# A change to a kernel

A Trainium2 kernel in raw Bass. Each change is traced through the code before it is run; then its result is given, and at the end why.

## The inputs

From the reference program:

~~~python
kernel_name = 'mk_vit_tower_d1_tok_img256_03ee64'
~~~

The reference program's inputs, by name, type and shape:

~~~text
x: float32 [4, 256, 56, 56]
L0_tok_w1: float32 [768, 256]
L0_tok_b1: float32 [768]
L0_tok_w2: float32 [256, 256]
L0_tok_b2: float32 [256]
L0_tok_pos_emb: float32 [7, 7]
L0_attn_qkv_w: float32 [256, 768]
L0_attn_qkv_b: float32 [768]
L0_attn_proj_w: float32 [256, 256]
L0_attn_proj_b: float32 [256]
L0_attn_rpb_table: float32 [127, 8]
L0_ffn_attention_mask: float32 [8, 1, 1, 4096]
L0_ffn_wr: float32 [256, 1]
L0_ffn_br: float32 [1]
L0_ffn_w1: float32 [256, 1024]
L0_ffn_b1: float32 [1024]
L0_ffn_w2: float32 [1024, 256]
L0_ffn_b2: float32 [256]
~~~

## The kernel

This version passes the check below. Parts that the changes do not touch are left out, as marked.

~~~python
from contextlib import ExitStack
import concourse.bass as bass
from concourse import mybir
ALU = mybir.AluOpType
ACT = mybir.ActivationFunctionType
AX = mybir.AxisListType
F32 = mybir.dt.float32
F32R = mybir.dt.float32r
B = 4
C = 256
CT = C // 128
SIDE = 56
N = SIDE * SIDE
NH = 8
DH = C // NH
WS = 4
GROUP = SIDE // 2 * WS
UNIT = 2 * GROUP
UNITS = B * N // UNIT
HALFROW = SIDE // 2
CH = 448
CHUNKS = B * N // CH
PER_IMAGE = N // CH
QT = 112
NQ = CH // QT
G = 2
HG = NH // G
FIRST = 64
KT = 1 + (N - FIRST) // 128
SLOTS = 5
STACK = 3 * DH
# ... lines 32 to 36 left out
EPS = 1e-5
def view(dram, offset, dims):
    return bass.AP(dram.tensor, offset, dims)
def setup_tables(nc, d):
    with ExitStack() as ctx:
        sb = lambda n, s, t=F32: ctx.enter_context(nc.sbuf_tensor(n, s, t))
        sem = lambda n: ctx.enter_context(nc.semaphore(n))
# ... lines 44 to 46 left out
        corner = sb("corner", [128, NH, 128])
# ... lines 48 to 59 left out
        def _(sp):
# ... lines 61 to 65 left out
            for v in range(4):
                for r in range(WS):
                    for p in range(WS):
                        src = view(d.pos_emb, (WS - 1 - r) * 7 + WS - 1 - p, [[0, 7], [7, WS], [1, WS]])
                        dst = table(v, (r * HALFROW + p) * GROUP,
# ... lines 71 to 83 left out
            for v in (2, 3):
                for r in range(WS):
                    for a, b in ((26, 24), (24, 26)):
                        dst = table(v, (r * HALFROW + a) * GROUP + b, [[GROUP, 2], [HALFROW, WS], [1, 2]])
# ... lines 88 to 123 left out
def window_attention(nc, d):
    with ExitStack() as ctx:
        sb = lambda n, s, t=F32: ctx.enter_context(nc.sbuf_tensor(n, s, t))
        ps = lambda n, s: ctx.enter_context(nc.psum_tensor(n, s, F32))
        sem = lambda n: ctx.enter_context(nc.semaphore(n))
# ... lines 129 to 132 left out
        ones = sb("ones", [GROUP, DH])
# ... lines 134 to 139 left out
        prob = [sb(f"prob{i}", [GROUP, NH, GROUP]) for i in range(2)]
# ... lines 141 to 147 left out
        consts_in, id_zero, id_set, ones_set, odd_in = (
            sem("consts_in"), sem("id_zero"), sem("id_set"), sem("ones_set"), sem("odd_in"))
# ... lines 150 to 160 left out
        def _(sp):
# ... lines 162 to 170 left out
            def pair(m, last_row):
# ... lines 172 to 175 left out
            def store(m, u):
                sp.wait_ge(o_kept, 4 * m + 2 * u + 2)
                sp.dma_start(d.a1[2 * m + u], oT[u][:, :, :]).then_inc(o_out[u], 16)
# ... lines 179 to 214 left out
        def _(pe):
# ... lines 216 to 218 left out
            def project(n, u):
                pe.wait_ge(x_in[u], 8 * (n - u) + 16)
                for job in range(2 * CT):
# ... lines 222 to 225 left out
                    for c in range(CT):
                        mm = nc.tensor.matmul(ps_q[:, job % 2, 0:UNIT], w[:, c, job * 128:(job + 1) * 128],
                                              xT[u][:, c, :], start=(c == 0), stop=(c == CT - 1))
                    mm.then_inc(qkv_ready, 1)
                for half in range(2):
                    pe.wait_ge(qk_kept, 2 * CT * n + 2 * CT - 1 + half)
                    for c in range(CT):
                        x = xT[u][:, c, half * GROUP:(half + 1) * GROUP]
                        mm = nc.tensor.matmul(ps_q[0:GROUP, half, 0:C], x, w[:, c, 2 * C:3 * C],
                                              start=(c == 0), stop=(c == CT - 1))
                    mm.then_inc(qkv_ready, 1)
            def scores(n, u, half):
                k = 2 * n + half
                pe.wait_ge(logit_ready, k)
                pe.wait_ge(qk_kept, 2 * CT * (n + 1))
                for c in range(CT):
                    for j in range(4):
                        rows = slice(32 * j, 32 * j + 32)
                        q = qk[u][rows, c, half * GROUP:(half + 1) * GROUP]
                        kk = qk[u][rows, CT + c, half * GROUP:(half + 1) * GROUP]
                        mm = nc.tensor.matmul(ps_s[:, j, c * GROUP:(c + 1) * GROUP], q, kk, start=True, stop=True)
                mm.then_inc(s_ready, 1)
            def weighted(n, u, half):
# ... lines 249 to 251 left out
                for h in range(NH):
                    mm = nc.tensor.transpose(ps_t[0:GROUP, h // 4, (h % 4) * GROUP:(h % 4 + 1) * GROUP],
# ... lines 254 to 262 left out
                for c in range(CT):
                    for j in range(4):
                        mm = nc.tensor.matmul(ps_t[32 * j:32 * j + 32, 0, (CT + c) * GROUP:(CT + c + 1) * GROUP],
                                              ones[:, :], probT[half][:, 2 * j + c, :], start=True, stop=True)
                mm.then_inc(o_ready, 1)
            def unit(n, u, more):
# ... lines 269 to 272 left out
                if more:
                    scores(n + 1, 1 - u, 0)
                weighted(n, u, 1)
            project(0, 0)
            scores(0, 0, 0)
            with pe.Fori(0, UNITS // 2 - 1) as m:
# ... lines 279 to 283 left out
        def _(dve):
            dve.wait_ge(consts_in, 16 * (3 + 2 * CT))
            def logits(n, u, half):
# ... lines 287 to 292 left out
                nc.vector.scalar_tensor_tensor(
                    out=logit[half][:, :, :].rearrange("p (j c) k -> p j (c k)", j=4),
                    in0=ps_s[:, :, 0:2 * GROUP], scalar=SCALE,
                    in1=table, op0=ALU.mult, op1=ALU.add).then_inc(logit_ready, 1)
                dve.wait_ge(logit_ready, k + 1)
                nc.vector.tensor_reduce(top[half][:, :], logit[half][:, :, :], AX.X, ALU.max).then_inc(top_ready, 1)
            def keep_v(n, u):
                for half in range(2):
                    dve.wait_ge(qkv_ready, JOBS * n + 2 * CT + 1 + half)
                    nc.vector.tensor_tensor(v[u][:, half, :], ps_q[0:GROUP, half, 0:C], bias_v[:, :],
                                            ALU.add).then_inc(v_kept, 1)
            def outputs(n, u, half):
# ... lines 305 to 311 left out
                dst = oT[u][:, :, :].rearrange("p c (r h k) -> p c h r k", r=WS, h=2)[:, :, half]
                for c in range(CT):
                    ins = nc.vector.tensor_tensor(
                        dst[:, c], ps_t[:, 0, c * GROUP:(c + 1) * GROUP].rearrange("p (r k) -> p r k", r=WS),
                        rden[:, c, :].rearrange("p (r k) -> p r k", r=WS), ALU.mult)
# ... lines 317 to 327 left out
            with dve.Fori(0, UNITS // 2 - 1) as m:
# ... lines 329 to 333 left out
        def _(act):
            act.wait_ge(consts_in, 16 * (3 + 2 * CT))
# ... lines 336 to 341 left out
            def exps(n, half):
                k = 2 * n + half
                act.wait_ge(shifted, k + 1)
                nc.scalar.activation(prob[half][:, :, :], logit[half][:, :, :], ACT.Exp).then_inc(prob_ready, 1)
# ... lines 346 to 360 left out
            with act.Fori(0, UNITS // 2 - 1) as m:
# ... lines 362 to 365 left out
def project_qkv(nc, d):
    with ExitStack() as ctx:
        sb = lambda n, s, t=F32: ctx.enter_context(nc.sbuf_tensor(n, s, t))
        ps = lambda n, s: ctx.enter_context(nc.psum_tensor(n, s, F32))
        sem = lambda n: ctx.enter_context(nc.semaphore(n))
        w_out = sb("w_out", [128, CT, C])
        w = sb("w_qkv2", [128, CT, 3 * C])
        bias_out = sb("bias_out", [QT, NQ, C])
        bias_v = sb("bias_v2", [QT, NQ, C])
        bias_col = sb("bias_col2", [128, 2 * CT])
        ident = sb("ident2", [128, 128])
        minus_half = sb("minus_half", [QT, NQ])
# ... lines 378 to 384 stand in the diff
        xnT = sb("xnT", [128, CT, CH])
        full = [sb(f"full{i}", [128, CH]) for i in range(2)]
        hi = [sb(f"hi{i}", [128, CH], F32R) for i in range(2)]
        lo = [sb(f"lo{i}", [128, CH], F32R) for i in range(2)]
        v = sb("v_rows", [QT, NQ, C])
        ps_h = ps("ps_h", [128, 2, 512])
# ... lines 391 to 393 left out
        consts_in, id_zero, id_set, half_set = sem("consts_in2"), sem("id_zero2"), sem("id_set2"), sem("half_set")
        a_in = [sem(f"a_in{i}") for i in range(2)]
        h_ready, h_kept, h_out = sem("h_ready"), sem("h_kept"), sem("h_out")
        stats_ready, mv_ready, veps_ready, rstd_ready, xn_ready = (
            sem("stats_ready"), sem("mv_ready"), sem("veps_ready"), sem("rstd_ready"), sem("xn_ready"))
        xT_ready, xT_kept, q_ready, full_ready, hi_ready, lo_ready, parts_out = (
            sem("xT_ready"), sem("xT_kept"), sem("q_ready"), sem("full_ready"), sem("hi_ready"), sem("lo_ready"),
# ... lines 401 to 407 stand in the diff
        def _(sp):
            sp.dma_start(w_out[:, :, :], d.w_tok_out.rearrange("(t p) n -> p t n", p=128)).then_inc(consts_in, 16)
            sp.dma_start(w[:, :, :], d.w_qkv.rearrange("(t p) n -> p t n", p=128)).then_inc(consts_in, 16)
            sp.dma_start(bias_col[:, :], d.b_qkv[0:2 * C].rearrange("(t p) -> p t", p=128),
                         allow_slow_non_contiguous=True).then_inc(consts_in, 16)
            sp.dma_start(bias_out[:, :, :], view(d.b_tok_out, 0, [[0, QT], [0, NQ], [1, C]])).then_inc(consts_in, 16)
            sp.dma_start(bias_v[:, :, :], view(d.b_qkv, 2 * C, [[0, QT], [0, NQ], [1, C]])).then_inc(consts_in, 16)
# ... lines 415 to 417 left out
            def stores(m):
                sp.wait_ge(h_kept, 2 * m + 2)
                sp.dma_start(d.h1[m], h1[:, :, :]).then_inc(h_out, 16)
# ... lines 421 to 429 left out
            with sp.Fori(0, CHUNKS // 2 - 1) as m2:
# ... lines 431 to 442 left out
        def _(pool):
            nc.gpsimd.memset(ident[:, :], 0.0).then_inc(id_zero, 1)
            pool.wait_ge(id_zero, 1)
            nc.gpsimd.affine_select(out=ident[:, :], in_=ident[:, :], compare_op=ALU.not_equal, fill=1.0, base=0,
                                    pattern=[[-1, 128]], channel_multiplier=1).then_inc(id_set, 1)
            nc.gpsimd.memset(minus_half[:, :], -0.5).then_inc(half_set, 1)
            pool.wait_ge(half_set, 1)
            def root(m):
                pool.wait_ge(veps_ready, m + 1)
                nc.gpsimd.tensor_tensor(rstd[:, :], veps[:, :], minus_half[:, :], ALU.pow).then_inc(rstd_ready, 1)
            def low(m, job):
                pool.wait_ge(hi_ready, QK * m + job + 1)
                pool.wait_ge(parts_out[job % 2], 32 * (QK // 2 * m + job // 2))
                nc.gpsimd.tensor_tensor(lo[job % 2][:, :], full[job % 2][:, :], hi[job % 2][:, :].bitcast(F32),
                                        ALU.subtract).then_inc(lo_ready, 1)
            root(0)
            with pool.Fori(0, CHUNKS - 1) as m:
# ... lines 460 to 465 left out
        def _(pe):
            pe.wait_ge(consts_in, 16 * 5)
            pe.wait_ge(id_set, 1)
            def hidden(m, i):
                pe.wait_ge(a_in[i], 16 * (m - i) + 32)
                pe.wait_ge(h_kept, 2 * m)
                for r in range(NQ):
                    for c in range(CT):
                        mm = nc.tensor.matmul(ps_h[0:QT, r // 2, (r % 2) * C:(r % 2 + 1) * C],
                                              aT[i][:, r // 2, c, (r % 2) * QT:(r % 2 + 1) * QT], w_out[:, c, :],
                                              start=(c == 0), stop=(c == CT - 1))
                    if r % 2:
                        mm.then_inc(h_ready, 1)
            def turn(m):
                pe.wait_ge(xn_ready, NQ * (m + 1))
                pe.wait_ge(xT_kept, CT * m)
                for c in range(CT):
                    for r in range(NQ):
                        mm = nc.tensor.transpose(ps_x[:, c, r * QT:(r + 1) * QT], xn[:, r, c * 128:(c + 1) * 128],
                                                 ident[0:QT, 0:QT])
                    mm.then_inc(xT_ready, 1)
            def project(m):
                pe.wait_ge(xT_kept, CT * (m + 1))
                for job in range(QK):
                    pe.wait_ge(full_ready, QK * m + job - job % 2)
                    for c in range(CT):
                        mm = nc.tensor.matmul(ps_q[:, job % 2, 0:CH], w[:, c, job * 128:(job + 1) * 128],
                                              xnT[:, c, :], start=(c == 0), stop=(c == CT - 1))
                    mm.then_inc(q_ready, 1)
                pe.wait_ge(v_kept, 2 * m)
                for r in range(NQ):
                    for c in range(CT):
                        mm = nc.tensor.matmul(ps_v[0:QT, r // 2, (r % 2) * C:(r % 2 + 1) * C],
                                              xnT[:, c, r * QT:(r + 1) * QT], w[:, c, 2 * C:3 * C],
                                              start=(c == 0), stop=(c == CT - 1))
                    if r % 2:
                        mm.then_inc(v_ready, 1)
# ... lines 503 to 507 left out
            with pe.Fori(0, CHUNKS // 2 - 1) as m2:
# ... lines 509 to 514 left out
        def _(dve):
            dve.wait_ge(consts_in, 16 * 5)
            def norm(m):
                dve.wait_ge(h_out, 16 * m)
                for a in range(2):
                    dve.wait_ge(h_ready, 2 * m + a + 1)
                    nc.vector.tensor_tensor(h1[:, 2 * a:2 * a + 2, :].rearrange("p r c -> p (r c)"), ps_h[0:QT, a, :],
                                            bias_out[:, 0:2, :].rearrange("p r c -> p (r c)"),
                                            ALU.add).then_inc(h_kept, 1)
# ... lines 524 to 539 stand in the diff
                    dve.wait_ge(q_ready, QK * m + job + 1)
                    dve.wait_ge(lo_ready, QK * m + job - job % 2)
                    if job < CT:
                        nc.vector.tensor_scalar(full[job % 2][:, :], ps_q[:, job % 2, 0:CH], bias_col[:, job:job + 1],
                                                SCALE, ALU.add, ALU.mult).then_inc(full_ready, 1)
                    else:
                        nc.vector.tensor_scalar(full[job % 2][:, :], ps_q[:, job % 2, 0:CH], bias_col[:, job:job + 1],
                                                None, ALU.add).then_inc(full_ready, 1)
                dve.wait_ge(v_out, 16 * m)
                for a in range(2):
                    dve.wait_ge(v_ready, 2 * m + a + 1)
                    nc.vector.tensor_tensor(v[:, 2 * a:2 * a + 2, :].rearrange("p r c -> p (r c)"), ps_v[0:QT, a, :],
                                            bias_v[:, 0:2, :].rearrange("p r c -> p (r c)"),
                                            ALU.add).then_inc(v_kept, 1)
            norm(0)
            with dve.Fori(0, CHUNKS - 1) as m:
# ... lines 556 to 559 left out
        def _(act):
            def keep_xT(m):
                act.wait_ge(v_ready, 2 * m)
                for c in range(CT):
                    act.wait_ge(xT_ready, CT * m + c + 1)
                    nc.scalar.activation(xnT[:, c, :], ps_x[:, c, 0:CH], ACT.Copy).then_inc(xT_kept, 1)
# ... lines 566 to 572 left out
            with act.Fori(0, CHUNKS - 1) as m:
# ... lines 574 to 576 left out
def full_attention(nc, d):
    with ExitStack() as ctx:
        sb = lambda n, s, t=F32: ctx.enter_context(nc.sbuf_tensor(n, s, t))
        ps = lambda n, s: ctx.enter_context(nc.psum_tensor(n, s, F32))
        sem = lambda n: ctx.enter_context(nc.semaphore(n))
        keys = [sb(f"keys{g}", [STACK + 1, HG, N], F32R) for g in range(G)]
        queries = [sb(f"queries{g}", [STACK + 1, HG, CH], F32R) for g in range(G)]
        values = [sb(f"values{g}", [128, KT, HG * DH]) for g in range(G)]
        corner = [sb(f"corner{g}", [128, 2, HG, 2 * QT], F32R) for g in range(G)]
# ... lines 586 to 592 stand in the diff
        rden = sb("rden3", [128, CH])
        out = [sb(f"out{i}", [128, CH]) for i in range(G)]
        ps_s = ps("ps_s3", [128, 2, 2, 512])
        ps_m = ps("ps_m", [128, 2, 512])
        ps_o = ps("ps_o", [128, 512])
        ps_d = ps("ps_d", [128, 512])
        s_ready, exp_done, tile_used = sem("s_ready3"), sem("exp_done"), sem("tile_used")
        m_ready, m_used = sem("m_ready"), sem("m_used")
        id_zero, id_set, idr_set, ones_set, row_set = (
            sem("id_zero3"), sem("id_set3"), sem("idr_set"), sem("ones_set3"), sem("row_set"))
        k_in, q_in = [sem(f"k_in{g}") for g in range(G)], [sem(f"q_in{g}") for g in range(G)]
        shift_ready, rows_ready, rows_kept, shift_in = (
            sem("shift_ready"), sem("rows_ready"), sem("rows_kept"), sem("shift_in"))
        tops_ready, den_ready, out_ready, out_out = sem("tops_ready"), sem("den_ready"), sem("out_ready"), [sem(f"out_out{g}") for g in range(G)]
        credits = sem("credits")
        HALVES = G * CHUNKS
        PAIRS = 2 * KT
        MAXES = HG * NQ * PER_IMAGE
        AHEAD = 2
        TILE_CREDIT = SLOTS - 1
        with nc.Block() as first:
            @first.vector
            def _(dve):
# ... lines 616 to 620 left out
                for g in range(G):
                    nc.vector.memset(keys[g][STACK:STACK + 1, :, :].bitcast(F32), 1.0).then_inc(credits, 1)
                dve.wait_ge(credits, G)
        block = ctx.enter_context(nc.Block())
        def keys_of(t):
            return (0, FIRST) if t == 0 else (FIRST + 128 * (t - 1), 128)
        @block.sync
        def _(sp):
            def scored(n, g):
                sp.wait_ge(s_ready, PAIRS * (2 * n + g - 1))
            def load_keys(b, g):
                if b is not FIRST_IMAGE:
                    scored(b * PER_IMAGE, g)
                for c in range(PER_IMAGE):
                    for row, part in ((0, 0), (DH, 1), (2 * DH, 0)):
                        src = d.k[b * PER_IMAGE + c, g, part].rearrange("(j d) n -> d j n", j=HG)
                        sp.dma_start(keys[g][row:row + DH, :, c * CH:(c + 1) * CH].bitcast(F32), src
                                     ).then_inc(k_in[g], 16)
            def load_values(b, g):
                if b is not FIRST_IMAGE:
                    sp.wait_ge(tile_used, TILE_CREDIT + KT * (2 * PER_IMAGE * b - 1 + g))
                cols = slice(g * HG * DH, (g + 1) * HG * DH)
                sp.dma_start(values[g][0:FIRST, 0, :], d.v_rows[b, 0:FIRST, cols]).then_inc(k_in[g], 16)
                sp.dma_start(values[g][:, 1:KT, :],
                             d.v_rows[b, FIRST:N, cols].rearrange("(t p) c -> p t c", p=128)).then_inc(k_in[g], 16)
                sp.wait_ge(k_in[g], 16 * (3 * PER_IMAGE + 2) * (b + 1))
            def load_queries(n, g, corner_or_zero):
                if n is not FIRST_IMAGE:
                    scored(n, g)
                for row, part in ((0, 0), (DH, 0), (2 * DH, 1)):
# ... lines 651 to 668 stand in the diff
            pool.wait_ge(id_zero, 1)
            nc.gpsimd.affine_select(out=ident[:, :], in_=ident[:, :], compare_op=ALU.not_equal, fill=1.0, base=0,
# ... lines 671 to 706 stand in the diff
                        j = 2 * pair + jj
                        o = ps_s[0:k, pair, jj, :]
                        last = t == KT - 1
                        mm = nc.tensor.matmul(o[:, 0:CH], keys[g][:, j, at:at + k], queries[g][:, j, :],
                                              start=True, stop=not last, skip_group_check=last)
                        if last:
                            for part in range(2):
# ... lines 714 to 750 stand in the diff
                        pe.wait_ge(rows_kept, h)
                    c, j, r = i // (HG * NQ), i // NQ % HG, i % NQ
                    pe.wait_ge(m_used, h * MAXES + i + 1)
                    o = ps_m[0:QT, i % 2, :]
                    q = queries[g][0:STACK, j, r * QT:(r + 1) * QT]
                    last = c == PER_IMAGE - 1 and r < 2
                    mm = nc.tensor.matmul(o[:, 0:CH], q, keys[g][0:STACK, j, c * CH:(c + 1) * CH],
                                          start=True, stop=not last, skip_group_check=last)
                    if last:
# ... lines 760 to 768 stand in the diff
                half(2 * n + 1, 1, n + 1, True, True)
                half(2 * n + 2, 0, n + 1, True, True)
            half(HALVES - 1, 1, 0, False, True)
            weigh(HALVES - 1, 1, KT - 1)
        @block.scalar
        def _(act):
            def half(h, g):
                for t in range(KT):
                    at, k = keys_of(t)
                    act.wait_ge(tile_used, h * KT + t)
                    for pair in range(2):
                        act.wait_ge(s_ready, h * PAIRS + 2 * t + pair + 1)
                        nc.scalar.activation(prob[0:k, t % SLOTS, 2 * pair:2 * pair + 2, :],
                                             ps_s[0:k, pair, :, 0:CH], ACT.Exp).then_inc(exp_done, 1)
            with act.Fori(0, CHUNKS) as n:
# ... lines 784 to 786 left out
        def _(dve):
            def maxima(h):
                for i in range(MAXES):
                    dve.wait_ge(m_ready, h * MAXES + i + 1)
                    nc.vector.tensor_reduce(tops[:, i % (HG * NQ), i // (HG * NQ):i // (HG * NQ) + 1],
                                            ps_m[0:QT, i % 2, 0:CH], AX.X, ALU.max).then_inc(m_used, 1)
                dve.wait_ge(m_used, AHEAD + (h + 1) * MAXES)
                nc.vector.tensor_reduce(shift[:, :], tops[:, :, :], AX.X, ALU.max, negate=True).then_inc(shift_ready, 1)
                dve.wait_ge(rows_ready, h + 1)
                dve.wait_ge(shift_in, 16 * h)
                nc.vector.tensor_copy(shift_rows[:, :], ps_m[0:HG * NQ, 0, 0:QT]).then_inc(rows_kept, 1)
            def outputs(h, g):
                dve.wait_ge(tile_used, TILE_CREDIT + KT * (h + 1))
                nc.vector.reciprocal(rden[:, :], ps_d[:, 0:CH]).then_inc(den_ready, 1)
# ... lines 801 to 806 stand in the diff
                outputs(2 * n, 0)
                maxima(2 * n + 2)
                outputs(2 * n + 1, 1)
                maxima(2 * n + 3)
            outputs(HALVES - 2, 0)
            outputs(HALVES - 1, 1)
def gated_ffn(nc, d):
    with ExitStack() as outer:
        osb = lambda n, s, t=F32: outer.enter_context(nc.sbuf_tensor(n, s, t))
        xnT = osb("xnT4", [128, CHUNKS, CT, CH])
        gate = osb("gate", [QT, B, PER_IMAGE * NQ])
        coef = osb("coef", [QT, B, PER_IMAGE * NQ])
# ... lines 819 to 821 left out
def project_out(nc, d, xnT, gate):
    with ExitStack() as ctx:
        sb = lambda n, s, t=F32: ctx.enter_context(nc.sbuf_tensor(n, s, t))
        ps = lambda n, s: ctx.enter_context(nc.psum_tensor(n, s, F32))
        sem = lambda n: ctx.enter_context(nc.semaphore(n))
        w = sb("w_proj", [128, CT, C])
        bias = sb("bias_proj", [QT, NQ, C])
        w_gate = sb("w_gate", [QT, C])
        b_gate = sb("b_gate", [QT, 1])
        ident = sb("ident4", [128, 128])
        minus_half = sb("minus_half4", [QT, NQ])
        aT = [sb(f"aT4{i}", [128, G, CH]) for i in range(2)]
        h1 = [sb(f"h1b{i}", [QT, NQ, C]) for i in range(2)]
# ... lines 835 to 841 stand in the diff
        base = sb("base", [QT, NQ, C])
        product = sb("product", [QT, NQ, C])
        dots = sb("dots", [QT, NQ])
        ps_h = ps("ps_h4", [128, 2, 512])
        ps_x = ps("ps_x4", [128, 2, 512])
        consts_in, id_zero, id_set, half_set = sem("consts_in4"), sem("id_zero4"), sem("id_set4"), sem("half_set4")
        a_in = [sem(f"a_in4{i}") for i in range(2)]
        biased, h_ready, h_kept = sem("biased"), sem("h_ready4"), sem("h_kept4")
        stats_ready, mv_ready, veps_ready, rstd_ready, xn_ready = (
            sem("stats_ready4"), sem("mv_ready4"), sem("veps_ready4"), sem("rstd_ready4"), sem("xn_ready4"))
# ... lines 852 to 858 stand in the diff
            sp.dma_start(w[:, :, :], d.w_proj.rearrange("(t p) n -> p t n", p=128)).then_inc(consts_in, 16)
            sp.dma_start(bias[:, :, :], view(d.b_proj, 0, [[0, QT], [0, NQ], [1, C]])).then_inc(consts_in, 16)
            sp.dma_start(w_gate[:, :], view(d.w_gate, 0, [[0, QT], [1, C]])).then_inc(consts_in, 16)
            sp.dma_start(b_gate[:, :], view(d.b_gate, 0, [[0, QT], [1, 1]])).then_inc(consts_in, 16)
            def load(m, i):
                for g in range(G):
                    sp.dma_start(aT[i][:, g, :], d.a2[2 * m + g]).then_inc(a_in[i], 16)
                sp.dma_start(h1[i][:, :, :], d.h1[m]).then_inc(a_in[i], 16)
            def store(m):
                sp.wait_ge(base_ready, m + 1)
                sp.dma_start(d.base[m], base[:, :, :]).then_inc(base_out, 16)
            load(0, 0)
            load(1, 1)
# ... lines 872 to 879 stand in the diff
            store(CHUNKS - 1)
            sp.wait_ge(base_out, 16 * CHUNKS)
            sp.wait_ge(gate_ready, CHUNKS)
            for b in range(B):
                sp.dma_start(d.gate[b].rearrange("(i p) -> p i", p=QT), gate[:, b, :],
                             allow_slow_non_contiguous=True).then_inc(gate_out, 16)
            sp.wait_ge(gate_out, 16 * B)
        @block.gpsimd
        def _(pool):
            nc.gpsimd.memset(ident[:, :], 0.0).then_inc(id_zero, 1)
            pool.wait_ge(id_zero, 1)
            nc.gpsimd.affine_select(out=ident[:, :], in_=ident[:, :], compare_op=ALU.not_equal, fill=1.0, base=0,
                                    pattern=[[-1, 128]], channel_multiplier=1).then_inc(id_set, 1)
            nc.gpsimd.memset(minus_half[:, :], -0.5).then_inc(half_set, 1)
            pool.wait_ge(half_set, 1)
            pool.wait_ge(consts_in, 64)
            def add_bias(m, i):
                pool.wait_ge(a_in[i], 24 * (m - i) + 48)
                pool.wait_ge(h_kept, 2 * m)
                nc.gpsimd.tensor_tensor(h1b[:, :, :], h1[i][:, :, :], bias[:, :, :], ALU.add).then_inc(biased, 1)
            def root(m):
                pool.wait_ge(veps_ready, m + 1)
                nc.gpsimd.tensor_tensor(rstd[:, :], veps[:, :], minus_half[:, :], ALU.pow).then_inc(rstd_ready, 1)
            def add_base(m):
                pool.wait_ge(xn_ready, NQ * (m + 1))
                pool.wait_ge(base_out, 16 * m)
                nc.gpsimd.tensor_tensor(base[:, :, :], h2[:, :, :], xn[:, :, :], ALU.add).then_inc(base_ready, 1)
            add_bias(0, 0)
            with pool.Fori(0, CHUNKS // 2 - 1) as m2:
# ... lines 909 to 919 left out
        def _(pe):
            pe.wait_ge(consts_in, 64)
            pe.wait_ge(id_set, 1)
            def hidden(m, i):
                pe.wait_ge(a_in[i], 24 * (m - i) + 48)
                pe.wait_ge(h_kept, 2 * m)
                for r in range(NQ):
                    for c in range(CT):
                        mm = nc.tensor.matmul(ps_h[0:QT, r // 2, (r % 2) * C:(r % 2 + 1) * C],
                                              aT[i][:, c, r * QT:(r + 1) * QT], w[:, c, :],
                                              start=(c == 0), stop=(c == CT - 1))
                    if r % 2:
                        mm.then_inc(h_ready, 1)
            def turn(m):
                pe.wait_ge(xn_ready, NQ * (m + 1))
                pe.wait_ge(xT_kept, CT * m)
                for c in range(CT):
                    for r in range(NQ):
                        mm = nc.tensor.transpose(ps_x[:, c, r * QT:(r + 1) * QT], xn[:, r, c * 128:(c + 1) * 128],
                                                 ident[0:QT, 0:QT])
                    mm.then_inc(xT_ready, 1)
            hidden(0, 0)
            with pe.Fori(0, CHUNKS // 2 - 1) as m2:
# ... lines 943 to 950 left out
        def _(act):
            with act.Fori(0, CHUNKS) as m:
                for c in range(CT):
                    act.wait_ge(xT_ready, CT * m + c + 1)
                    nc.scalar.activation(xnT[:, m, c, :], ps_x[:, c, 0:CH], ACT.Copy).then_inc(xT_kept, 1)
        @block.vector
        def _(dve):
            dve.wait_ge(consts_in, 64)
            def norm(m, gates):
                dve.wait_ge(biased, m + 1)
                dve.wait_ge(base_ready, m)
                for a in range(2):
                    dve.wait_ge(h_ready, 2 * m + a + 1)
                    nc.vector.tensor_tensor(h2[:, 2 * a:2 * a + 2, :].rearrange("p r c -> p (r c)"), ps_h[0:QT, a, :],
                                            h1b[:, 2 * a:2 * a + 2, :].rearrange("p r c -> p (r c)"),
                                            ALU.add).then_inc(h_kept, 1)
# ... lines 967 to 982 stand in the diff
                    nc.vector.tensor_tensor_reduce(product[:, r, :], xn[:, r, :], w_gate[:, :], 1.0, 0.0, ALU.mult,
                                                   ALU.add, dots[:, r:r + 1]).then_inc(dots_ready, 1)
                dve.wait_ge(dots_ready, NQ * (m + 1))
                nc.vector.tensor_scalar(gates, dots[:, :], b_gate[:, 0:1], None, ALU.add).then_inc(gate_ready, 1)
            flat = gate[:, :, :].rearrange("p b i -> p (b i)")
            with dve.Fori(0, CHUNKS) as m:
                norm(m, flat[:, bass.ds(m * NQ, NQ)])
def rank_gates(nc, d, gate, coef):
    with ExitStack() as ctx:
        sb = lambda n, s, t=F32: ctx.enter_context(nc.sbuf_tensor(n, s, t))
        sem = lambda n: ctx.enter_context(nc.semaphore(n))
        TILES = N // QT
        row = [sb(f"gate_row{i}", [QT, N]) for i in range(B)]
# ... lines 996 to 1000 left out
        earlier = sb("earlier", [QT, QT])
        row_in = [sem(f"row_in{b}") for b in range(B)]
# ... lines 1003 to 1008 left out
        def _(sp):
            for b in range(B):
# ... lines 1011 to 1018 left out
        def _(dve):
# ... lines 1020 to 1022 left out
            for b in range(B):
# ... lines 1024 to 1027 left out
                for i in range(TILES):
                    a, z = i * QT, (i + 1) * QT
                    mine = own[:, i:i + 1]
                    def tally(lo, hi, op, slot):
                        nc.vector.tensor_scalar(hits[:, slot, lo:hi], row[b][:, lo:hi], mine, 0.0, op, ALU.add,
# ... lines 1033 to 1041 left out
                    nc.vector.scalar_tensor_tensor(out=hits[:, 3, a:z], in0=row[b][:, a:z], scalar=mine,
                                                   in1=earlier[:, :], op0=ALU.is_equal, op1=ALU.mult,
                                                   accum_out=count[:, i, 3:4]).then_inc(counted, 1)
                dve.wait_ge(counted, OPS * (b + 1))
                nc.vector.tensor_reduce(rank[:, :], count[:, :, :], AX.X, ALU.add).then_inc(ranked, 1)
# ... lines 1047 to 1049 left out
                nc.vector.tensor_tensor(coef[:, b, :], own[:, :], kept[:, :], ALU.mult).then_inc(coef_ready, 1)
                dve.wait_ge(coef_ready, b + 1)
def ffn(nc, d, xnT, coef):
    with ExitStack() as ctx:
        sb = lambda n, s, t=F32: ctx.enter_context(nc.sbuf_tensor(n, s, t))
        ps = lambda n, s: ctx.enter_context(nc.psum_tensor(n, s, F32))
        sem = lambda n: ctx.enter_context(nc.semaphore(n))
# ... lines 1057 to 1062 left out
        hT = sb("hT", [128, HT, CH])
# ... lines 1064 to 1068 left out
        consts_in, h_ready, h_kept = sem("consts_in5"), sem("h_ready5"), sem("h_kept5")
        y_ready, y_kept, coefs_set, out_ready, out_out = (
# ... lines 1071 to 1073 left out
        def _(sp):
            sp.dma_start(w_up[:, :, :], d.w_up.rearrange("(t p) n -> p t n", p=128)).then_inc(consts_in, 16)
            sp.dma_start(w_down[:, :, :], d.w_down.rearrange("(t p) n -> p t n", p=128)).then_inc(consts_in, 16)
            sp.dma_start(b_up[:, :], d.b_up.rearrange("(t p) -> p t", p=128),
                         allow_slow_non_contiguous=True).then_inc(consts_in, 16)
            sp.dma_start(b_down[:, :, :], view(d.b_down, 0, [[0, QT], [0, 2], [1, C]])).then_inc(consts_in, 16)
            def load(m, i):
                sp.dma_start(base[i][:, :, :], d.base[m]).then_inc(base_in[i], 16)
            def store(m):
                sp.wait_ge(out_ready, NQ * (m + 1))
                sp.dma_start(d.out[m].rearrange("(i p) c -> p i c", p=QT), out[:, :, :]).then_inc(out_out, 16)
            load(0, 0)
            load(1, 1)
            with sp.Fori(0, CHUNKS // 2 - 1) as m2:
                for i in range(2):
                    store(2 * m2 + i)
# ... lines 1090 to 1094 left out
        def _(pe):
            pe.wait_ge(consts_in, 64)
            def up(m, t):
# ... lines 1098 to 1101 left out
                for c in range(CT):
                    mm = nc.tensor.matmul(ps_h[:, t % 4, 0:CH], w_up[:, c, t * 128:(t + 1) * 128], xnT[:, m, c, :],
                                          start=(c == 0), stop=(c == CT - 1))
                mm.then_inc(h_ready, 1)
            def down(m, r):
                pe.wait_ge(h_kept, HT * (m + 1))
                pe.wait_ge(y_kept, NQ * m)
                for t in range(HT):
                    mm = nc.tensor.matmul(ps_y[0:QT, r, 0:C], hT[:, t, r * QT:(r + 1) * QT], w_down[:, t, :],
# ... lines 1111 to 1127 left out
        def _(dve):
            dve.wait_ge(consts_in, 64)
            flat = coef[:, :, :].rearrange("p b i -> p (b i)")
            def chunk(m, i):
                dve.wait_ge(out_ready, NQ * m)
                nc.vector.tensor_copy(coefs[:, :], flat[:, bass.ds(m * NQ, NQ)]).then_inc(coefs_set, 1)
                dve.wait_ge(coefs_set, m + 1)
                dve.wait_ge(base_in[i], 8 * (m - i) + 16)
                dve.wait_ge(out_out, 16 * m)
                for r in range(NQ):
                    dve.wait_ge(y_ready, NQ * m + r + 1)
                    nc.vector.tensor_tensor(y[:, r, :], ps_y[0:QT, r, 0:C], b_down[:, 0, :], ALU.add).then_inc(y_kept, 1)
                for r in range(NQ):
                    dve.wait_ge(y_kept, NQ * m + r + 1)
                    nc.vector.scalar_tensor_tensor(out=out[:, r, :], in0=y[:, r, :], scalar=coefs[:, r:r + 1],
                                                   in1=base[i][:, r, :], op0=ALU.mult, op1=ALU.add
                                                   ).then_inc(out_ready, 1)
# ... lines 1145 to 1155 left out
    d.corner = scratch("corner_parts", [G, 128, 2, HG, 128])
    d.no_corner = scratch("no_corner", [G, 128, 2, HG, 128])
    d.a1 = scratch("window_out", [UNITS, 128, CT, UNIT])
    d.h1 = scratch("hidden1", [CHUNKS, QT, NQ, C])
# ... lines 1160 to 1163 left out
    d.a2 = scratch("attention_out", [G * CHUNKS, 128, CH])
# ... lines 1165 to 1214 left out
~~~

## The check

Each version is built for the chip and then run in the instruction-level simulator with its race detector on. The run must end, and the outputs must be finite and agree with the reference within bounds. A version can fail by a data race, a semaphore race, a deadlock, NaN or inf, wrong values, a read of memory that it has not written, or a refusal by the build. The simulator fills memory that was never written with NaN and refuses most reads of bytes that still belong to an earlier tile.

## Change 1, to the kernel above

~~~diff
--- before.py
+++ after.py
@@ -378,7 +378,8 @@
         aT = [sb(f"aT{i}", [128, 2, CT, UNIT]) for i in range(2)]
         h1 = sb("h1", [QT, NQ, C])
         stats = sb("stats", [QT, NQ, 6])
-        mv = sb("mv", [QT, NQ, 2])
+        both = sb("both", [QT, NQ, 2])
+        apart, mean, within, between = (sb(n, [QT, NQ]) for n in ("apart", "mean", "within", "between"))
         veps = sb("veps", [QT, NQ])
         rstd = sb("rstd", [QT, NQ])
         xn = sb("xn", [QT, NQ, C])
@@ -401,7 +402,6 @@
             [sem(f"parts_out{i}") for i in range(2)])
         v_ready, v_kept, v_out = sem("v_ready"), sem("v_kept2"), sem("v_out")
         block = ctx.enter_context(nc.Block())
-        CONSTS = 16 * 5
         QK = 2 * CT
         SCALE = float(DH) ** -0.5
         @block.sync
@@ -524,16 +524,21 @@
                 dve.wait_ge(h_kept, 2 * m + 2)
                 for r in range(NQ):
                     nc.vector.bn_stats(stats[:, r, :], h1[:, r, :]).then_inc(stats_ready, 1)
-                for r in range(NQ):
-                    dve.wait_ge(stats_ready, NQ * m + r + 1)
-                    dve.wait_ge(consts_in, CONSTS)
-                    nc.vector.bn_aggr(mv[:, r, :], stats[:, r, :]).then_inc(mv_ready, 1)
-                dve.wait_ge(mv_ready, NQ * (m + 1))
-                nc.vector.tensor_scalar(veps[:, :], mv[:, :, 1], EPS, None, ALU.add).then_inc(veps_ready, 1)
+                dve.wait_ge(stats_ready, NQ * (m + 1))
+                nc.vector.tensor_tensor(both[:, :, :], stats[:, :, 1:3], stats[:, :, 4:6], ALU.add).then_inc(mv_ready, 1)
+                nc.vector.tensor_tensor(apart[:, :], stats[:, :, 1], stats[:, :, 4], ALU.subtract).then_inc(mv_ready, 1)
+                dve.wait_ge(mv_ready, 5 * m + 2)
+                nc.vector.tensor_scalar(mean[:, :], both[:, :, 0], 0.5, None, ALU.mult).then_inc(mv_ready, 1)
+                nc.vector.tensor_scalar(within[:, :], both[:, :, 1], 1.0 / C, EPS, ALU.mult,
+                                        ALU.add).then_inc(mv_ready, 1)
+                nc.vector.scalar_tensor_tensor(out=between[:, :], in0=apart[:, :], scalar=0.25, in1=apart[:, :],
+                                               op0=ALU.mult, op1=ALU.mult).then_inc(mv_ready, 1)
+                dve.wait_ge(mv_ready, 5 * (m + 1))
+                nc.vector.tensor_tensor(veps[:, :], within[:, :], between[:, :], ALU.add).then_inc(veps_ready, 1)
                 dve.wait_ge(rstd_ready, m + 1)
                 dve.wait_ge(xT_ready, CT * m)
                 for r in range(NQ):
-                    nc.vector.tensor_scalar(xn[:, r, :], h1[:, r, :], mv[:, r, 0:1], rstd[:, r:r + 1],
+                    nc.vector.tensor_scalar(xn[:, r, :], h1[:, r, :], mean[:, r:r + 1], rstd[:, r:r + 1],
                                             ALU.subtract, ALU.mult).then_inc(xn_ready, 1)
             def keep(m):
                 for job in range(QK):
@@ -586,7 +591,7 @@
         prob = sb("prob", [128, SLOTS, HG, CH])
         ident = sb("ident3", [128, 128])
         ident_r = sb("ident_r", [128, 128], F32R)
-        ones = sb("ones3", [128, DH])
+        ones = sb("ones3", [128, 2, DH])
         tops = sb("tops", [QT, HG * NQ, PER_IMAGE])
         shift = sb("shift", [QT, HG * NQ])
         shift_rows = sb("shift_rows", [HG * NQ, QT], F32R)
@@ -651,18 +656,34 @@
                     sp.dma_start(queries[g][row:row + DH, :, :].bitcast(F32),
                                  d.q[n, g, part].rearrange("(j d) n -> d j n", j=HG)).then_inc(q_in[g], 16)
                 sp.dma_start(corner[g][:, :, :, 0:128].bitcast(F32), corner_or_zero[g]).then_inc(q_in[g], 16)
-            def image(b, first_chunk):
+            def shifts(h, g):
+                sp.wait_ge(rows_kept, h + 1)
+                sp.dma_start(queries[g][STACK:STACK + 1, :, :].rearrange("p j n -> p (j n)").bitcast(F32),
+                             shift_rows[:, :].bitcast(F32)).then_inc(shift_in, 16)
+            def store(h, g):
+                sp.wait_ge(out_ready, h + 1)
+                sp.dma_start(d.a2[h], out[g][:, :]).then_inc(out_out[g], 16)
+            def chunk(b, n, first_of_image, corner_or_zero):
                 for g in range(G):
-                    load_keys(b, g)
-                    load_values(b, g)
-                    load_queries(first_chunk, g, d.corner)
+                    if first_of_image:
+                        load_keys(b, g)
+                        load_values(b, g)
+                    load_queries(n, g, corner_or_zero)
+                    if n is not FIRST_IMAGE:
+                        store(2 * n - 2 + g, g)
+                    shifts(2 * n + g, g)
+            FIRST_IMAGE = 0
+            chunk(FIRST_IMAGE, FIRST_IMAGE, True, d.corner)
+            with sp.Fori(1, PER_IMAGE) as c:
+                chunk(FIRST_IMAGE, c, False, d.no_corner)
+            with sp.Fori(1, B) as b:
+                chunk(b, b * PER_IMAGE, True, d.corner)
                 with sp.Fori(1, PER_IMAGE) as c:
-                    for g in range(G):
-                        load_queries(b * PER_IMAGE + c, g, d.no_corner)
-            FIRST_IMAGE = 0
-            image(FIRST_IMAGE, FIRST_IMAGE)
-            with sp.Fori(1, B) as b:
-                image(b, b * PER_IMAGE)
+                    chunk(b, b * PER_IMAGE + c, False, d.no_corner)
+            for g in range(G):
+                store(HALVES - G + g, g)
+            for g in range(G):
+                sp.wait_ge(out_out[g], 16 * CHUNKS)
         @block.gpsimd
         def _(pool):
             nc.gpsimd.memset(ident[:, :], 0.0).then_inc(id_zero, 1)
@@ -671,36 +692,19 @@
                                     pattern=[[-1, 128]], channel_multiplier=1).then_inc(id_set, 1)
             pool.wait_ge(id_set, 1)
             nc.gpsimd.tensor_copy(ident_r[:, :], ident[:, :]).then_inc(idr_set, 1)
-            nc.gpsimd.memset(ones[:, :], 1.0).then_inc(ones_set, 1)
+            nc.gpsimd.memset(ones[:, 1, :], 1.0).then_inc(ones_set, 1)
             for g in range(G):
                 nc.gpsimd.memset(corner[g][:, :, :, 128:2 * QT].bitcast(F32), 0.0).then_inc(ones_set, 1)
-            def shifts(h, g):
-                pool.wait_ge(rows_kept, h + 1)
-                pool.wait_ge(id_set, 1)
-                pool.dma_start(queries[g][STACK:STACK + 1, :, :].rearrange("p j n -> p (j n)").bitcast(F32),
-                               shift_rows[:, :].bitcast(F32)).then_inc(shift_in, 16)
-            def store(h, g):
-                pool.wait_ge(out_ready, h + 1)
-                pool.wait_ge(id_set, 1)
-                pool.dma_start(d.a2[h], out[g][:, :]).then_inc(out_out[g], 16)
-            shifts(0, 0)
-            shifts(1, 1)
-            with pool.Fori(0, CHUNKS - 1) as n:
-                store(2 * n, 0)
-                shifts(2 * n + 2, 0)
-                store(2 * n + 1, 1)
-                shifts(2 * n + 3, 1)
-            store(HALVES - 2, 0)
-            store(HALVES - 1, 1)
-            for g in range(G):
-                pool.wait_ge(out_out[g], 16 * CHUNKS)
         @block.tensor
         def _(pe):
             pe.wait_ge(idr_set, 1)
-            pe.wait_ge(ones_set, 1 + G)
-            def scores(h, g, t):
+            pe.wait_ge(ones_set, 4 + 2 * G)
+            def scores(h, g, t, spread):
                 at, k = keys_of(t)
                 for pair in range(2):
+                    spread()
+                    if pair:
+                        spread()
                     i = 2 * t + pair
                     pe.wait_ge(exp_done, h * PAIRS + i + 1)
                     for jj in range(2):
@@ -714,37 +718,40 @@
                                 mm = nc.tensor.matmul(o[:, 0:2 * QT], ident_r[:, :], corner[g][:, part, j, :],
                                                       start=False, stop=part == 1, skip_group_check=True)
                     mm.then_inc(s_ready, 1)
-            def weigh(h, g, t):
-                at, k = keys_of(t)
+            def weigh(h, g, t, spread=None):
                 pe.wait_ge(exp_done, AHEAD + h * PAIRS + 2 * t + 2)
                 if t == 0:
                     pe.wait_ge(out_ready, h)
-                    pe.wait_ge(idr_set, 1)
-                for dst, use in ((ps_o, None), (ps_d, ones)):
-                    for j in range(HG):
-                        lhs = ones[0:k, :] if use is not None else values[g][0:k, t, j * DH:(j + 1) * DH]
-                        mm = nc.tensor.matmul(dst[j * DH:(j + 1) * DH, 0:CH], lhs, prob[0:k, t % SLOTS, j, :],
-                                              start=(t == 0), stop=(t == KT - 1))
+                for j in range(HG):
+                    mm = nc.tensor.matmul(ps_o[j * DH:(j + 1) * DH, 0:CH], values[g][:, t, j * DH:(j + 1) * DH],
+                                          prob[:, t % SLOTS, j, :], start=(t == 0), stop=(t == KT - 1))
+                if spread:
+                    spread()
+                for j in range(HG):
+                    mm = nc.tensor.matmul(ps_d[j * DH:(j + 1) * DH, 0:CH], ones[:, int(t > 0), :],
+                                          prob[:, t % SLOTS, j, :], start=(t == 0), stop=(t == KT - 1))
                 mm.then_inc(tile_used, 1)
             def turn(h):
                 pe.wait_ge(shift_ready, h + 1)
                 nc.tensor.transpose(ps_m[0:HG * NQ, 0, 0:QT], shift[:, :], ident[0:QT, 0:QT]).then_inc(rows_ready, 1)
             def half(h, g, chunk_next, has_next, has_before):
                 pe.wait_ge(shift_in, 16 * (h + 1))
-                done = 0
+                done = [0]
+                def spread(n=1):
+                    if has_next and done[0] < min(MAXES, STEP * (t + 1 - LEAD)):
+                        maxima(h + 1, 1 - g, chunk_next, done[0], done[0] + n)
+                        done[0] += n
                 for t in range(KT):
-                    scores(h, g, t)
+                    scores(h, g, t, spread)
                     if t > 0:
-                        weigh(h, g, t - 1)
+                        weigh(h, g, t - 1, spread)
                     elif has_before:
-                        weigh(h - 1, 1 - g, KT - 1)
-                    if has_next and t >= LEAD:
-                        upto = min(MAXES, done + STEP)
-                        maxima_of(h + 1, 1 - g, chunk_next, done, upto)
-                        done = upto
+                        weigh(h - 1, 1 - g, KT - 1, spread)
+                    spread()
+                    spread()
                     if has_next and t == TURN_AT:
                         turn(h + 1)
-            def maxima_of(h, g, chunk, a, b):
+            def maxima(h, g, chunk, a, b):
                 for i in range(a, b):
                     if i == 0:
                         pe.wait_ge(q_in[g], 64 * (chunk + 1))
@@ -760,9 +767,9 @@
                         mm = nc.tensor.matmul(o[:, CH - 128:CH], corner[g][:, 0, j, r * QT:(r + 1) * QT],
                                               ident_r[:, :], start=False, stop=True, skip_group_check=True)
                     mm.then_inc(m_ready, 1)
-            LEAD, STEP = 3, 6
-            TURN_AT = LEAD + -(-MAXES // STEP) + 1
-            maxima_of(0, 0, 0, 0, MAXES)
+            LEAD, STEP = 2, 6
+            TURN_AT = LEAD + -(-MAXES // STEP)
+            maxima(0, 0, 0, 0, MAXES)
             turn(0)
             half(0, 0, 0, True, False)
             with pe.Fori(0, CHUNKS - 1) as n:
@@ -801,6 +808,11 @@
                 dve.wait_ge(den_ready, h + 1)
                 dve.wait_ge(out_out[g], 8 * (h - g))
                 nc.vector.tensor_tensor(out[g][:, :], ps_o[:, 0:CH], rden[:, :], ALU.mult).then_inc(out_ready, 1)
+            nc.vector.memset(ones[0:FIRST, 0, :], 1.0).then_inc(ones_set, 1)
+            nc.vector.memset(ones[FIRST:128, 0, :], 0.0).then_inc(ones_set, 1)
+            nc.vector.memset(prob[FIRST:128, 0, :, :], 0.0).then_inc(ones_set, 1)
+            for g in range(G):
+                nc.vector.memset(values[g][FIRST:128, 0, :], 0.0).then_inc(ones_set, 1)
             maxima(0)
             maxima(1)
             with dve.Fori(0, CHUNKS - 1) as n:
@@ -835,7 +847,8 @@
         h1b = sb("h1_biased", [QT, NQ, C])
         h2 = sb("h2", [QT, NQ, C])
         stats = sb("stats4", [QT, NQ, 6])
-        mv = sb("mv4", [QT, NQ, 2])
+        both = sb("both4", [QT, NQ, 2])
+        apart, mean, within, between = (sb(n, [QT, NQ]) for n in ("apart4", "mean4", "within4", "between4"))
         veps = sb("veps4", [QT, NQ])
         rstd = sb("rstd4", [QT, NQ])
         xn = sb("xn4", [QT, NQ, C])
@@ -852,7 +865,6 @@
         xT_ready, xT_kept, base_ready, base_out = (
             sem("xT_ready4"), sem("xT_kept4"), sem("base_ready"), sem("base_out"))
         dots_ready, gate_ready, gate_out = sem("dots_ready"), sem("gate_ready"), sem("gate_out")
-        CONSTS = 64
         block = ctx.enter_context(nc.Block())
         @block.sync
         def _(sp):
@@ -872,8 +884,8 @@
             with sp.Fori(0, CHUNKS // 2 - 1) as m2:
                 for i in range(2):
                     m = 2 * m2 + i
+                    sp.wait_ge(biased, m + 1)
                     sp.wait_ge(h_ready, 2 * m + 2)
-                    sp.wait_ge(biased, m + 1)
                     load(m + 2, i)
                     store(m)
             store(CHUNKS - 2)
@@ -967,16 +979,21 @@
                 dve.wait_ge(h_kept, 2 * m + 2)
                 for r in range(NQ):
                     nc.vector.bn_stats(stats[:, r, :], h2[:, r, :]).then_inc(stats_ready, 1)
-                for r in range(NQ):
-                    dve.wait_ge(stats_ready, NQ * m + r + 1)
-                    dve.wait_ge(consts_in, CONSTS)
-                    nc.vector.bn_aggr(mv[:, r, :], stats[:, r, :]).then_inc(mv_ready, 1)
-                dve.wait_ge(mv_ready, NQ * (m + 1))
-                nc.vector.tensor_scalar(veps[:, :], mv[:, :, 1], EPS, None, ALU.add).then_inc(veps_ready, 1)
+                dve.wait_ge(stats_ready, NQ * (m + 1))
+                nc.vector.tensor_tensor(both[:, :, :], stats[:, :, 1:3], stats[:, :, 4:6], ALU.add).then_inc(mv_ready, 1)
+                nc.vector.tensor_tensor(apart[:, :], stats[:, :, 1], stats[:, :, 4], ALU.subtract).then_inc(mv_ready, 1)
+                dve.wait_ge(mv_ready, 5 * m + 2)
+                nc.vector.tensor_scalar(mean[:, :], both[:, :, 0], 0.5, None, ALU.mult).then_inc(mv_ready, 1)
+                nc.vector.tensor_scalar(within[:, :], both[:, :, 1], 1.0 / C, EPS, ALU.mult,
+                                        ALU.add).then_inc(mv_ready, 1)
+                nc.vector.scalar_tensor_tensor(out=between[:, :], in0=apart[:, :], scalar=0.25, in1=apart[:, :],
+                                               op0=ALU.mult, op1=ALU.mult).then_inc(mv_ready, 1)
+                dve.wait_ge(mv_ready, 5 * (m + 1))
+                nc.vector.tensor_tensor(veps[:, :], within[:, :], between[:, :], ALU.add).then_inc(veps_ready, 1)
                 dve.wait_ge(rstd_ready, m + 1)
                 dve.wait_ge(xT_ready, CT * m)
                 for r in range(NQ):
-                    nc.vector.tensor_scalar(xn[:, r, :], h2[:, r, :], mv[:, r, 0:1], rstd[:, r:r + 1],
+                    nc.vector.tensor_scalar(xn[:, r, :], h2[:, r, :], mean[:, r:r + 1], rstd[:, r:r + 1],
                                             ALU.subtract, ALU.mult).then_inc(xn_ready, 1)
                 for r in range(NQ):
                     dve.wait_ge(xn_ready, NQ * m + r + 1)
~~~

### Trace

1. Hunks in order.
   - `project_qkv`: `mv` becomes `both`, `apart`, `mean`, `within`, `between`; `CONSTS` and a repeated `consts_in` wait go; `bn_aggr` is replaced by arithmetic on `stats`; `mv_ready` gets 5 increments per chunk.
   - `full_attention`: `ones` becomes `[128, 2, DH]`.
   - SP takes over `shifts` and `store` from Pool, in a new `chunk` order (`queries`, `shift_in`, `out_out`).
   - Pool loses those DMAs and sets only `ones[:, 1, :]`.
   - PE: `ones_set` threshold 4+2G; `weigh` reads all 128 partitions at t = 0; maxima are interleaved through `spread`; LEAD and TURN_AT change.
   - DVE gains memsets of `ones`, `prob`, `values`.
   - `project_out`: the same norm rewrite, and two SP waits swapped.

2. Norm arithmetic. `both` sums columns 1:3 and 4:6, and `apart` is column 1 minus column 4. If each triple is count, mean, count times variance over half the row, then mean = sum/2 and variance = (sum of M2)/C + (difference)²/4. The code has 0.5, `1.0 / C` with EPS, and `0.25 * apart * apart`. This agrees for equal halves of 128 with C = 256. The Trainium skill does not give the triple's layout; this is a small remaining doubt.

3. Norm ordering. The skill's VectorE page warns that a same-engine read after write needs a semaphore. `dve.wait_ge(stats_ready, NQ * (m + 1))` covers the statistics: 4, 8, ..., 112. For m = 0, `both` and `apart` bring `mv_ready` to 2 and the wait is 2; three more bring 5 and the wait is 5. For m = 27 the values are 137 and 140. `veps` reads `within` and `between` after the 5(m+1) wait, and `mean` is covered by the same wait. Is the next write of `mean` ordered after its readers? In `project_out`, `xn_ready` is waited in the dots loop. In `project_qkv`, the order of `keep` and `norm` in the loop is left out, but `keep(m)` waits on `q_ready`, which needs `xT_kept`, hence `xn_ready`; if `norm(m + 1)` came first, its own `mv_ready` wait before `mean` is rewritten counts later DVE instructions and so would cover those reads. `within` and `between` are consumed before `rstd_ready` can rise. The removed `consts_in` waits are covered by the block-start waits of 16*5 and 64. All operands are fp32 SBUF tiles at partition 0, legal on DVE.

4. `ones_set` count. Pool: 1 for `ones` plus G = 2 for corners, making 3. DVE: two `ones` parts, one `prob`, two `values`, making 5. The total is 8, and `pe.wait_ge(ones_set, 4 + 2 * G)` is 8. Every increment is needed, so no subset can meet the wait.

5. Full-height t = 0 reads. FIRST = 64, KT = 1 + 3072/128 = 25. Who writes the upper 64 partitions? `values[g][FIRST:128, 0, :]` is zeroed by DVE; the DMAs write `[0:FIRST, 0]` and `[:, 1:KT]`, so they never touch it, in the first image or later ones. `ones[64:128, 0]` is zero, and `int(t > 0)` selects index 0 only at t = 0. `prob[64:128, 0]` is zeroed before the first read. In later halves slot 0 holds exponentials of t = 20 there, finite after the maximum is subtracted, and finite times zero is zero.

6. Race on `prob` slot 0? At t = 0 ACT writes partitions 0:64, disjoint from the memset. At t = 5 ACT waits `tile_used >= h*25 + 5`; with credit 4 that means `weigh(h, 0)` is complete, and PE entered only after `ones_set` 8. The increment sits on the last `ps_d` matmul; matmuls complete in program order by the skill's TensorE page, so the earlier `ps_o` reads are covered. This closes.

7. `spread` counts. MAXES = 4*4*7 = 112. Calls per t: pair 0 one, pair 1 two, `weigh` one, afterwards two: six. `t` is the loop variable of `half`, bound before any call. The cap is 6(t−1): t = 0 gives −6 and t = 1 gives 0, so nothing; t = 2 gives 6; t = 10 reaches 54; t = 19 reaches 108; t = 20 adds 4 to make 112. TURN_AT = 2 + 19 = 21, after the last maximum and below 25. Nothing is skipped or out of order.

8. Does interleaving break PSUM groups? `spread` runs before a score pair or between the `ps_o` and `ps_d` sets. Maxima use `ps_m`, a different bank, and each maximum is opened and closed in one iteration. `m_used` with 2 credits protects bank i%2. `turn` writes bank 0 after `shift_ready`, and the next maxima wait on `rows_kept`. No collision appears.

9. PE against DVE. In `half(h)` at t = 0, `weigh(h-1, 24)` releases `outputs(h-1)`; DVE then takes `maxima(h+1)`, which PE starts at t = 2. `weigh(h, 0)` at t = 1 waits `out_ready >= h`, supplied by that output. For h = 0 the value is 0, and DVE does `maxima(0)`, `maxima(1)` first. The final half has `has_next` false. No inversion.

10. SP order per half h is loads(h), `store(h-2)`, `shifts(h)`. Can SP block on something that needs a later SP command?
    - Start: loads(0), then `shifts(0)` waits `rows_kept` 1, fed by PE `maxima(0)` and `turn(0)` from `q_in[0]` = 64. Then loads(1) serve `maxima(1)` in half 0 at t = 2, and `shifts(1)` follows `turn(1)` at t = 21.
    - Middle: loads(h) wait for the scores of half h−2, which need no later SP command. `store(h-2)` needs `outputs(h-2)`, released in `half(h-1)` at t = 0, whose `shift_in` came from `shifts(h-1)` earlier. `shifts(h)` needs `turn(h)` at t = 21 of `half(h-1)`, whose maxima need no SP command later than loads(h).
    - Image start, h = 14: `tile_used` needs 4 + 25*13, halves 0 to 12; `weigh(12, 24)` occurs in `half(13)` at t = 0, before PE needs `q_in` at t = 2.
    - End: `store(54)`, `store(55)`, then each `out_out` reaches 16*28 = 448.
    
    No cycle.

11. Buffer reuse under SP. `outputs(h)` waits `out_out[g] >= 8(h-g)`, all prior stores of that g. `shift_rows` is rewritten only after `shift_in >= 16h`, so two shifts never overlap and their 16 partial increments cannot mix. Row 96 of `queries[g]` is rewritten after half h−2's scores. The SP DMAs move fp32 to fp32 without cast, which the DMA page permits on HWDGE. `n is not FIRST_IMAGE` is false only for the literal 0, so `store(-2)` is not emitted.

12. The remaining swap of `biased` and `h_ready` waits leaves the same conjunction before `load`. Growth is 64 bytes in each norm stage and 128 bytes for `ones`.

13. Nothing followed to a failure. The riskiest new access is the full-partition read of `prob` slot 0 at t = 0; the DVE memset together with the `ones_set` 8 wait closes it. The remaining doubts are the statistics layout and the unseen loop bodies. The forecast is a pass.

Verdict before the run: it passes the check (chance of passing: 88 in 100).

### Result

The version passed the check.

## Why change 1 passed

A near version failed with a data race:

~~~text
RaceCondition: Serialization hazard (Pool instruction with Q7 core 4 writing SBUF partitions 64-79 then Pool instruction with Q7 core 0 writing SBUF partitions 64-79): the earlier instruction is Pool instruction #295 and engine Pool is only synchronized with Pool instructions through #293 when the current instruction issues; two Q7 cores both reading, or both writing, the same 16 SBUF partitions at the same time can corrupt data and hang the Pool engine (seen on trn2 hardware). Make the Pool engine wait for the earlier instruction's completion before it issues the current one.
Earlier instruction:
[cut]
~~~

From that version to this one:

~~~diff
--- before.py
+++ after.py
@@ -694,9 +694,5 @@
             nc.gpsimd.tensor_copy(ident_r[:, :], ident[:, :]).then_inc(idr_set, 1)
             nc.gpsimd.memset(ones[:, 1, :], 1.0).then_inc(ones_set, 1)
-            nc.gpsimd.memset(ones[0:FIRST, 0, :], 1.0).then_inc(ones_set, 1)
-            nc.gpsimd.memset(ones[FIRST:128, 0, :], 0.0).then_inc(ones_set, 1)
-            nc.gpsimd.memset(prob[FIRST:128, 0, :, :], 0.0).then_inc(ones_set, 1)
             for g in range(G):
-                nc.gpsimd.memset(values[g][FIRST:128, 0, :], 0.0).then_inc(ones_set, 1)
                 nc.gpsimd.memset(corner[g][:, :, :, 128:2 * QT].bitcast(F32), 0.0).then_inc(ones_set, 1)
         @block.tensor
@@ -708,4 +704,6 @@
                 for pair in range(2):
                     spread()
+                    if pair:
+                        spread()
                     i = 2 * t + pair
                     pe.wait_ge(exp_done, h * PAIRS + i + 1)
@@ -811,4 +809,9 @@
                 dve.wait_ge(out_out[g], 8 * (h - g))
                 nc.vector.tensor_tensor(out[g][:, :], ps_o[:, 0:CH], rden[:, :], ALU.mult).then_inc(out_ready, 1)
+            nc.vector.memset(ones[0:FIRST, 0, :], 1.0).then_inc(ones_set, 1)
+            nc.vector.memset(ones[FIRST:128, 0, :], 0.0).then_inc(ones_set, 1)
+            nc.vector.memset(prob[FIRST:128, 0, :, :], 0.0).then_inc(ones_set, 1)
+            for g in range(G):
+                nc.vector.memset(values[g][FIRST:128, 0, :], 0.0).then_inc(ones_set, 1)
             maxima(0)
             maxima(1)
~~~

The easiest place to break was where the constants for the full-height t = 0 tile are set. In this version Pool's stage memsets, `ones[:, 1, :]` and the `corner` padding, all start at partition 0 and span 128, so each Q7 core keeps the same 16 partitions throughout. The pieces starting at `FIRST` = 64 are on `nc.vector`.

The near version issued them from Pool. Cores are counted from the operand's start partition, so core 0 of a memset at 64 writes 64-79, which core 4 of a start-0 memset writes. The message gives the deciding rule: Pool must wait for the earlier instruction. It says the earlier one is #295, with synchronization only through #293. Likely #295 is `ones[:, 1, :]` and the later one `ones[FIRST:128, 0, :]`, with no wait between; the message does not print the lines.

PE still waits for 4 + 2G = 8: three Pool increments and five from DVE.

The second differing place also matters (not run): with one `spread()` per pair, a t gives five calls, so t = 2 to 21 yields 100 of 112 maxima. `turn` at t = 21 would then wait on a `shift_ready` that needs all 112. With six calls the 112th falls at t = 20.

On a chip. No chip run of this version is shown, and a pass in the simulator leaves that open.

The trace in hindsight. The forecast was right. Step 4's count of 8, steps 5 and 6 on the zeroed halves, and step 7's six calls (108 by t = 19, 112 at t = 20) carried it.

The trace did not test Pool against Pool: step 4 lists the memsets by engine but not their start partitions, which is what the near version got wrong, so its reasons leave that risk unaddressed. Step 13 names the `prob` slot 0 read as riskiest instead.

The pass settles, in the simulator, step 2's doubt about the `bn_stats` triple. Steps 3 and 13 left unseen loop bodies open; the pass shows no fault there on the simulated run.

To carry over. When memsets are added to or moved between engines, list the start partition of each Pool instruction: two that overlap but start at different partitions put different Q7 cores on the same partitions and, where both read or both write them, need a completion wait or an explicit drain between them.
